# A change to a kernel

A Trainium2 kernel in raw Bass. Each change is traced through the code before it is run; then its result is given, and at the end why.

## The kernel

This version passes the check below. Parts that the changes do not touch are left out, as marked.

~~~python
import concourse.bass as bass
from concourse import mybir
from contextlib import ExitStack
P = 128
SG = 8
def network(nc, a, out, N, E):
    fp32, i32, bf16 = mybir.dt.float32, mybir.dt.int32, mybir.dt.bfloat16
    ALU, ACT = mybir.AluOpType, mybir.ActivationFunctionType
    AX = mybir.AxisListType.X
    PE_ = mybir.EngineType.PE
    SP_ = mybir.EngineType.SP
    D = a["x"].shape[1]
# ... lines 13 to 15 left out
    NR = a["L3_gnn_rule_ids"].shape[0]
    TE = -(-E // P)
    TN = -(-N // P)
    SLOTS = -(-(TE + TN - 1) // (2 * SG)) * 2 * SG
    G = SLOTS // SG
    SC = -(-SLOTS // P)
    NT = TN + 1
    assert NT % 2 == 0 and SLOTS - (TE + TN - 1) <= 1 and G % 2 == 0
    M = NT // 2
    C = NT * D
# ... lines 26 to 29 left out
    with ctx:
        def sb(name, shape, dt=fp32):
            return ctx.enter_context(nc.sbuf_tensor(name, shape, dt))
        def sem(name):
            return ctx.enter_context(nc.semaphore(name))
        def dram(name, shape, dt=fp32):
            return nc.dram_tensor(name, shape, dt, kind="Internal").ap()
        pack_d = dram("edge_pack", (TE, 4 * P), i32)
        dst_d = dram("dst_shifted", (TE + 1, P), i32)
        ea_d = dram("edge_attr_padded", (TE * P, ED))
        table0_d = dram("table0", (NT * P, R0 * D))
# ... lines 41 to 46 stand in the diff
        def early(rows_, shape, dt=fp32):
            n = 1
            for k in shape:
                n *= k
            x = flat[0:rows_, taken[0]:taken[0] + n]
            taken[0] += n
            assert taken[0] <= SLOTS * D
            if dt != fp32:
                x = x.bitcast(dt)
            if len(shape) == 1:
                return x
            names = "abcd"[:len(shape)]
            return x.rearrange(f"p ({' '.join(names)}) -> p {' '.join(names)}", **dict(zip(names, shape)))
        ident = sb("ident", [P, P])
# ... lines 61 to 66 stand in the diff
        zero_i = early(1, [P], i32)
        w0 = early(P, [R0, D])
# ... lines 69 to 73 left out
        w1c = early(P, [4, D])
# ... lines 75 to 91 left out
        def row(name):
            return rows[:, ROWS.index(name), :].unsqueeze(1).broadcast_to([P, NT, D])
# ... lines 94 to 105 left out
        drel = sb("drel", [P, SLOTS])
        idx0 = early(P, [SLOTS], i32)
        idx1 = early(P, [SLOTS], i32)
        idx3 = sb("idx3", [P, SLOTS], i32)
        seg_start = sb("seg_start", [P, SC, P])
        seg_end = sb("seg_end", [P, SC, P])
# ... lines 112 to 134 stand in the diff
        msg = sb("msg", [P, 2, SG, D])
        stage = early(P, [4, R0 * D])
        base = sb("base", [P, SC * P])
        rule_e = sb("rule_e", [P, SC * P, NR])
        pack = early(P, [SC, 4, P], i32)
# ... lines 140 to 145 stand in the diff
        tp = [ps[:, 2048:2560], ps[:, 2560:3072]]
        eb = [ps[:, 3072:3584], ps[:, 3584:4096]]
        def rows_in(t, q):
            return t.rearrange("p a b -> p (a b)")[:, q * SC * P:(q + 1) * SC * P].rearrange("p (c k) -> p c k", c=SC)
        keep_s, keep_e, open_s, open_e, f1, f2, f3 = [rows_in(t[:, :, :], q) for t, q in ((u, 0), (u, 1), (u, 2), (v, 0), (v, 1), (v, 2), (hT, 0))]
        prob = oh[:, :, :, :].rearrange("p b s k -> p (b s k)").rearrange("p (r c k) -> p r c k", r=NR, c=SC)
# ... lines 152 to 158 stand in the diff
        carry_col = sb("carry_col", [P, SC, NR])
        def products(x, w=D):
            return x.rearrange("p (q y) -> p q y", q=2)[:, :, 0:M * w].rearrange("p q (m d) -> p q m d", d=w)
        def by_parity(t):
            return t.rearrange("p (m q) d -> p q m d", q=2)
        def row2(name):
            return rows[:, ROWS.index(name), :].unsqueeze(1).unsqueeze(1).broadcast_to([P, 2, M, D])
        def tiles(x):
            return x[:, 0:C].rearrange("p (t d) -> p t d", t=NT)
        S = {}
        def s(name):
            if name not in S:
                S[name] = sem(name)
# ... lines 172 to 181 stand in the diff
            n = [nc.snap(word & ((1 << NBITS) - 1), min_val=0, max_val=NT - 1)]
            for j in range(SG - 1):
                n.append(nc.snap(n[-1] + ((word >> (NBITS + j)) & 1), min_val=0, max_val=NT - 1))
            return n
        def tables(eng, l, half):
            for b in range(4):
                half(l, 0, b, l == 0)
            with eng.Fori(1, NT // 4) as it:
                for b in range(4):
# ... lines 191 to 206 stand in the diff
        WEIGHTS = []
        def weight(dst, src):
# ... lines 209 to 231 left out
        def _(sp):
# ... lines 233 to 247 left out
            for d, w in WEIGHTS:
                sp.dma_start(d, w).then_inc(s("weights"), 16)
            sp.dma_start(ea_d[0:E, :].rearrange("(p k) d -> p (k d)", p=16), a["edge_attr_32"].rearrange("(p k) d -> p (k d)", p=16)).then_inc(s("ea_scratch"), 16)
            sp.dma_start(ea_d[E:TE * P, :].rearrange("n d -> (n d)").unsqueeze(0), zeros[0:1, :].unsqueeze(1).broadcast_to([1, (TE * P - E) * ED // 512, 512])).then_inc(s("ea_scratch"), 16)
            def table_out(l, n, b, table):
                sp.wait_ge(s("tabA"), NT * l + n + 1)
                sp.wait_ge(s("tabB"), NT * l + n + 1)
                sp.dma_start(table[bass.ds(n * P, P), :], stage[:, b, :]).then_inc(tab[b], 16)
            def tables_out(l, table):
                with sp.Fori(0, NT // 4) as it:
                    for b in range(4):
                        table_out(l, 4 * it + b, b, table)
# ... lines 260 to 280 stand in the diff
            sp.wait_ge(s("stored"), 32)
        @block.gpsimd
# ... lines 283 to 288 stand in the diff
                                    pattern=[[-1, P]], channel_multiplier=1).then_inc(s("const"), 1)
            pool.wait_ge(s("init"), INIT)
            dflat = dst_d.rearrange("t k -> (t k)")
            pool.dma_start(dflat[0:1].unsqueeze(0), fill_i[0:1, 0:1]).then_inc(s("scratch_fill"), 16)
            pool.dma_start(dflat[E + 1:(TE + 1) * P].unsqueeze(0), fill_i[0:1, 0:(TE + 1) * P - E - 1]).then_inc(s("scratch_fill"), 16)
# ... lines 294 to 296 left out
            for c in range(SC):
                n = min(P, SLOTS - c * P)
                at_ = bass.IndirectOffsetOnAxis(ap=slot_ti[0:n, c:c + 1], axis=0)
                nc.gpsimd.indirect_dma_start(pack[0:n, c, :, :].rearrange("p a k -> p (a k)"), None, pack_d[:, :], at_).then_inc(s("packed"), 16)
                nc.gpsimd.indirect_dma_start(dprev[0:n, c, :], None, dst_d[:, :], at_).then_inc(s("packed"), 16)
                nc.gpsimd.indirect_dma_start(dnext[0:n, c, :], None, dst_d[:, :], at_, element_offset=2).then_inc(s("packed"), 16)
# ... lines 303 to 325 stand in the diff
            chain = [0]
            def link(ins):
                chain[0] += 1
                ins.then_inc(s("dve"), 1)
                dve.wait_ge(s("dve"), chain[0])
# ... lines 331 to 334 left out
            V.memset(xs[:, TN - 1:NT, :], 0.0).then_inc(s("init"), 1)
            V.memset(w1c[:], 0.0).then_inc(s("init"), 1)
            V.memset(pack[:, SC - 1, :, :], 0).then_inc(s("init"), 1)
            V.memset(dprev[:, SC - 1, :], 0).then_inc(s("init"), 1)
            V.memset(dnext[:, SC - 1, :], 0).then_inc(s("init"), 1)
            V.memset(dst_rows[:, SC - 1, :], 0).then_inc(s("init"), 1)
# ... lines 341 to 347 stand in the diff
            V.tensor_tensor(reach[:], reach[:], slot_t[:], ALU.add).then_inc(s("reach"), 1)
            dve.wait_ge(s("reach_row"), 1)
# ... lines 350 to 354 left out
            V.tensor_scalar(slot_n128[:], slot_n[:], float(P), None, ALU.mult).then_inc(s("slot_t"), 1)
# ... lines 356 to 365 left out
            src_, dst_, t16, t8 = (pack[:, :, j, :] for j in range(4))
            link(V.scalar_tensor_tensor(work[0], src_, float(R0), t16, ALU.mult, ALU.add))
            link(V.tensor_copy(work[1], src_))
# ... lines 369 to 375 stand in the diff
            for seg, other in ((seg_start, dprev), (seg_end, dnext)):
# ... lines 377 to 381 left out
            dve.sem_inc(s("tables_made"), 1)
# ... lines 383 to 385 left out
            dve.sem_inc(s("wT_sb"), 1)
            sums = [0]
# ... lines 388 to 416 stand in the diff
            def table_half(l, q, b, first=False):
# ... lines 418 to 421 left out
                if l == 0:
                    V.tensor_copy(stage[:, b, 0:512], acc[:, (b % 2) * 1024:(b % 2) * 1024 + 512]).then_inc(s("tabA"), 1)
                else:
                    V.tensor_tensor(stage[:, b, :].rearrange("p (r q d) -> p r q d", q=2, d=D)[:, :, 1, :],
# ... lines 426 to 439 stand in the diff
            link(V.tensor_scalar(rcnt[:], cnt[:], 1.0, None, ALU.max))
            link(V.reciprocal(rcnt[:], rcnt[:]))
# ... lines 442 to 487 stand in the diff
            dve.wait_ge(s("rel_ps"), 1)
            dve.wait_ge(s("rule_ps"), 1)
            V.tensor_copy(ruleT[:], aux[0:D, 512:512 + NR]).then_inc(s("rule_sb"), 1)
            link(V.tensor_scalar(rel_key[:], aux[:, 0:R3 * D].rearrange("p (r d) -> p r d", r=R3), 1.0 / D, None, ALU.mult))
            link(V.tensor_tensor(rel_key[:], rel_key[:], rows[:, ROWS.index("L3_gnn_Wk_bias"), :].unsqueeze(1).broadcast_to([P, R3, D]), ALU.add))
# ... lines 493 to 525 stand in the diff
            def run_column(t, k):
# ... lines 527 to 600 left out
            V.tensor_scalar(f1[:], f1[:], 1.0 / NR, None, ALU.mult).then_inc(s("sm"), 1)
            dve.wait_ge(s("sm_ps"), steps[0] + 1)
            link(V.tensor_copy(base[:], aux[:, 0:L]))
# ... lines 604 to 627 stand in the diff
                A.activation(std[:], var[:], ACT.Sqrt).then_inc(s("std"), 1)
            def take_transposed(dest):
                for m in range(0, M, 4):
                    n = min(4, M - m)
                    act.wait_ge(s("T_ps"), moved[0] + 1)
                    A.copy(dest[:, m:m + n, :], tp[moved[0] % 2][:, 0:n * P].rearrange("p (m k) -> p m k", m=n)).then_inc(s("T_sb"), 1)
                    moved[0] += 1
            def table_half(l, q, b, first=False):
# ... lines 636 to 639 left out
                if l == 0:
                    A.copy(stage[:, b, 512:1024], acc[:, (b % 2) * 1024 + 512:(b % 2) * 1024 + 1024]).then_inc(s("tabB"), 1)
# ... lines 642 to 651 stand in the diff
            root()
# ... lines 653 to 688 stand in the diff
        @block.tensor
        def _(pe):
            T = nc.tensor
# ... lines 692 to 698 stand in the diff
            last.then_inc(s("reach_row"), 1)
            pe.wait_ge(s("slot_t"), 1)
            for c in range(SC):
                last = T.transpose(aux[0:1, 512 + c * P:512 + (c + 1) * P], slot_n[:, c:c + 1], ident[:])
            last.then_inc(s("rows_ps"), 1)
            pe.wait_ge(s("work"), 1)
            for j in range(4):
                for c in range(SC):
                    last = T.transpose(aux[:, 512 * j + c * P:512 * j + (c + 1) * P], work[j][:, c, :], ident[:])
                last.then_inc(s("work_T"), 1)
# ... lines 709 to 712 left out
            def node_transposes(src, signal, count):
                pe.wait_ge(s(signal), count)
                for m in range(0, M, 4):
                    if moved[0] >= 2:
                        pe.wait_ge(s("T_sb"), moved[0] - 1)
                    for j in range(m, min(M, m + 4)):
                        last = T.transpose(tp[moved[0] % 2][:, (j - m) * P:(j - m + 1) * P], src[:, 2 * j:2 * j + 2, :].rearrange("p t d -> p (t d)"), ident[:])
# ... lines 720 to 731 left out
            def table_ps(l, n):
# ... lines 733 to 737 left out
                at_ = (n % 2) * 1024
                if l == 0:
                    for r in range(2):
                        last = T.matmul(acc[:, at_ + 512 * r:at_ + 512 * r + 512], lhs, w0[hf].rearrange("p r d -> p (r d)")[:, 512 * r:512 * r + 512], start=True, stop=True)
                else:
                    T.matmul(acc[:, at_:at_ + 512], lhs, wr3[hf].rearrange("p r d -> p (r d)"), start=True, stop=True)
                    last = T.matmul(acc[:, at_ + 512:at_ + 512 + D], lhs, wk1[hf], start=True, stop=True)
                last.then_inc(s("tab_ps"), 1)
# ... lines 746 to 748 left out
            def sum_into_nodes(b, n, rows_, counts=False):
                for j in range(SG):
                    last = T.matmul(acc[:, bass.ds(n[j] * D, D)], oh[:, b, j, :], rows_[:, j, :], start=False, stop=True, skip_group_check=True)
                    if counts:
# ... lines 753 to 774 stand in the diff
                table_ps(0, n)
# ... lines 776 to 786 left out
            node_products((acc, D, [(hT, w1ab[:, 0, :])]), (aux, D, [(hT, w1ab[:, 1, :])]))
# ... lines 788 to 830 stand in the diff
            node_products((acc, D, [(hT, w3[:, 0, :]), (uT, w3[:, 1, :])]))
# ... lines 832 to 835 left out
            for r in range(R3):
                last = T.matmul(aux[:, r * D:(r + 1) * D], rel_sum[0:D, r:r + 1].broadcast_to([D, P]), wk2[:], start=True, stop=True)
            last.then_inc(s("rel_ps"), 1)
            pe.wait_ge(s("rule_rows"), 16)
            T.matmul(aux[0:D, 512:512 + NR], rule_rows[:], ident[0:NR, 0:NR], start=True, stop=True).then_inc(s("rule_ps"), 1)
            pe.wait_ge(s("rule_sb"), 1)
            T.matmul(aux[:, 1024:1024 + NR], wk3[:].rearrange("p q d -> p (q d)"), ruleT[:], start=True, stop=True).then_inc(s("rule_ps"), 1)
# ... lines 843 to 846 left out
            pe.wait_ge(s("qn"), 3)
            for n in range(NT):
# ... lines 849 to 872 stand in the diff
                    T.transpose(acc[:, r * SC * P + c * P:r * SC * P + (c + 1) * P], rule_e[:, c * P:(c + 1) * P, r], ident[:])
                for e in range(2):
                    at_ = 512 + e * SC * P + c * P
                    last = T.transpose(aux[0:NR, at_:at_ + P], row_keep[:, e, c, :], ident[:])
            last.then_inc(s("sm_ps"), 1)
            for j, n in enumerate((1, 1, NR, NR)):
                pe.wait_ge(s("sm"), 2 * j + 2)
                for c in range(SC):
                    last = T.transpose(aux[0:n, 512 + c * P:512 + (c + 1) * P], row_end[:, c, 0:n], ident[:])
                last.then_inc(s("sm_ps"), 1)
                pe.wait_ge(s("sm"), 2 * j + 3)
                for c in range(SC):
                    at_ = c * P + j % 2
                    last = T.matmul(aux[:, 1024 + c * NR:1024 + (c + 1) * NR], carry[:, at_:at_ + P], ident[0:NR, 0:NR], start=True, stop=True)
                last.then_inc(s("sm_ps"), 1)
            pe.wait_ge(s("sm"), 10)
            for c in range(SC):
                last = T.transpose(aux[:, c * P:(c + 1) * P], f1[:, c, :], ident[:])
            last.then_inc(s("sm_ps"), 1)
            clear_sums()
            with pe.Fori(0, G // 2) as it:
# ... lines 894 to 900 stand in the diff
       "L2_gnn_w1", "L2_gnn_b1", "L2_gnn_w2", "L2_gnn_b2", "L2_gnn_w3", "L2_gnn_b3", "L2_gnn_w4", "L2_gnn_b4", "L2_gnn_gamma", "L2_gnn_beta",
       "L3_gnn_rule_ids", "L3_gnn_W_r", "L3_gnn_Wq_w", "L3_gnn_Wq_bias", "L3_gnn_Wk_w", "L3_gnn_Wk_bias", "L3_gnn_rule_emb", "L3_gnn_bias",
# ... lines 903 to 914 left out
~~~

## The check

Each version is built for the chip and then run in the instruction-level simulator with its race detector on. The run must end, and the outputs must be finite and agree with the reference within bounds. A version can fail by a data race, a semaphore race, a deadlock, NaN or inf, wrong values, a read of memory that it has not written, or a refusal by the build. The simulator fills memory that was never written with NaN and refuses most reads of bytes that still belong to an earlier tile.

## Change 1, to the kernel above

~~~diff
--- before.py
+++ after.py
@@ -41,6 +41,7 @@
         table1_d = dram("table1", (NT * P, D))
         table2_d = dram("table2", (NT * P, D))
         table3_d = dram("table3", (NT * P, R3 * 2 * D))
+        drel_d = dram("slot_node", (SLOTS, P), bf16)
         values = sb("values", [P, SLOTS, D])
         flat = values[:, :, :].rearrange("p s d -> p (s d)")
         taken = [0]
@@ -61,6 +62,8 @@
         ident_h = sb("ident_h", [P, P], bf16)
         iota_n = sb("iota_n", [P, P])
         iota_slot = sb("iota_slot", [P, SC])
+        iota_p = sb("iota_p", [P, 1])
+        carry_room = sb("carry_room", [P, 3 * SC * P])
         zeros = sb("zeros", [P, 512])
         ones = sb("ones", [P, 1])
         fill_i = early(1, [2 * P], i32)
@@ -112,23 +115,24 @@
         valid = sb("valid", [P, SC, P])
         xs = sb("xs", [P, NT, D])
         h = sb("h", [P, NT, D])
-        u = sb("u", [P, NT, D])
-        v = sb("v", [P, NT, D])
+        uvT = sb("uvT", [P, 3 * C])
+        u = uvT[:, 0:C].rearrange("p (t d) -> p t d", d=D)
+        v = uvT[:, C:2 * C].rearrange("p (t d) -> p t d", d=D)
+        hT = uvT[:, 2 * C:3 * C].rearrange("p (m k) -> p m k", k=P)
         mean = sb("mean", [P, NT])
         var = sb("var", [P, NT])
         std = sb("std", [P, NT])
         cnt = sb("cnt", [P, NT])
         rcnt = sb("rcnt", [P, NT])
-        hT = sb("hT", [P, M, P])
         uT = early(P, [M, P])
         qn = sb("qn", [P, 3, NT, D + NR], bf16)
-        idx_ring = sb("idx_ring", [P, 2, SG], i32)
-        got = sb("got", [P, 2, SG, 2 * D])
-        got1 = [got[:, b, :, :].rearrange("p s d -> p (s d)")[:, 0:SG * D].rearrange("p (s d) -> p s d", s=SG) for b in range(2)]
+        RING = 4
+        got1 = early(P, [RING, SG, D])
+        got3 = uvT[:, 0:RING * SG * 2 * D].rearrange("p (b s d) -> p b s d", b=RING, s=SG)
         oh = sb("oh", [P, 2, SG, P])
         oh_bytes = sb("oh_bytes", [P, 2 * SG * P])
         half = SG * P
-        ohb = oh_bytes[:, 0:half].bitcast(bf16).rearrange("p (b s k) -> p b s k", b=2, s=SG)
+        drow = oh_bytes[:, 0:half].bitcast(bf16).rearrange("p (b s k) -> p b s k", b=2, s=SG)
         ohT = oh_bytes[:, half:2 * half].bitcast(bf16).rearrange("p (b s k) -> p b s k", b=2, s=SG)
         ea = early(P, [2, SG * ED])
         eaT = early(P, [2, 2, P])
@@ -140,6 +144,7 @@
         dprev = early(P, [SC, P], i32)
         dnext = early(P, [SC, P], i32)
         work = [early(P, [SC, P]) for _ in range(4)]
+        drel_rows = early(P, [SC, P // 2]).bitcast(bf16)
         ps = ctx.enter_context(nc.psum_tensor("ps", [P, 4096], fp32))
         acc = ps[:, 0:2048]
         aux = ps[:, 2048:4096]
@@ -152,7 +157,7 @@
         total = oh_bytes[:, :].rearrange("p (r c k) -> p r c k", r=NR, c=SC)
         row_keep = sb("row_keep", [P, 2, SC, NR])
         row_end = sb("row_end", [P, SC, NR])
-        idle = got[:, :, :, :].rearrange("p b s d -> p (b s d)")
+        idle = carry_room[:, :]
         carry_keep = idle[0:NR, 0:2 * SC * P].rearrange("r (e l) -> r e l", e=2)
         carry_pen = idle[0:1, 2 * SC * P:3 * SC * P]
         carry = msg[:, :, :, :].rearrange("p b s d -> p (b s d)")[0:NR, 0:SC * P + 1]
@@ -172,10 +177,13 @@
             return S[name]
         for name in ("init", "const", "scratch", "x_in", "weights", "dst_in", "dve"):
             s(name)
-        gat = [s("gathered0"), s("gathered1")]
+        gat = [s(f"gathered{b}") for b in range(RING)]
+        drows = [s("drow_in0"), s("drow_in1")]
         eas = [s("ea_in0"), s("ea_in1")]
         tab = [s(f"table_out{b}") for b in range(4)]
         INIT = 11
+        NB = G // RING
+        assert G % RING == 0
         def slot_tiles(engine, g):
             word = nc.values_load(n_row[0:1, bass.ds(g, 1)], engines=[engine], min_val=0, max_val=(1 << (NBITS + SG - 1)) - 1,
                                   skip_runtime_bounds_check_because="counted on the chip from the destinations")
@@ -191,16 +199,14 @@
                     half(l, it, b)
             for n in range(NT // 4 * 4, NT):
                 half(l, n // 4, n % 4)
-        def skewed(eng, before, after):
-            before(0, 0)
-            with eng.Fori(0, G // 2 - 1) as it:
-                before(it, 1)
-                after(it, 0)
-                before(it + 1, 0)
-                after(it, 1)
-            before(G // 2 - 1, 1)
-            after(G // 2 - 1, 0)
-            after(G // 2 - 1, 1)
+        def groups(eng, step):
+            with eng.Fori(0, NB - 1) as it:
+                for b in range(RING):
+                    step(RING * it + b, b, G)
+            for b in range(RING):
+                step(RING * (NB - 1) + b, b, RING - b)
+        def landed(eng, l, g, b):
+            eng.wait_ge(gat[b], (l * NB + 1) * PER + (g - b) * (PER // RING))
         NW = 0
         block = ctx.enter_context(nc.Block())
         PER = SG * 16
@@ -260,21 +266,33 @@
                 for n in range(NT // 4 * 4, NT):
                     table_out(l, n, n % 4, table)
             tables_out(0, table0_d)
-            for l, (src_, table) in enumerate(((h, table1_d), (u, table2_d))):
+            sp.wait_ge(s("work"), 1)
+            sp.dma_start(drel_d[0:(SC - 1) * P, :].rearrange("(c p) k -> p c k", p=P), drel_rows[:, 0:SC - 1, :]).then_inc(s("drel_out"), 16)
+            sp.dma_start(drel_d[(SC - 1) * P:SLOTS, :], drel_rows[0:SLOTS - (SC - 1) * P, SC - 1, :]).then_inc(s("drel_out"), 16)
+            sp.wait_ge(s("drel_out"), 32)
+            for l, (src_, table) in enumerate(((h[:], table1_d), (u, table2_d))):
                 sp.wait_ge(s("plain_table"), l + 1)
-                sp.dma_start(table.rearrange("(t p) d -> p t d", p=P), src_[:]).then_inc(s("plain_table_out"), 16)
+                sp.dma_start(table.rearrange("(t p) d -> p t d", p=P), src_).then_inc(s("plain_table_out"), 16)
             def ea_in(g, b):
                 n = slot_tiles(SP_, g)
                 t = [nc.snap(g * SG + j - n[j], min_val=0, max_val=TE - 1) for j in range(SG)]
                 sp.wait_ge(s("eaT_ps"), g + 1)
                 for j in range(SG):
                     sp.dma_start(ea[:, b, j * ED:(j + 1) * ED], ea_d[bass.ds(t[j] * P, P), :]).then_inc(eas[b], 16)
+            def drow_in(k, g, b):
+                sp.wait_ge(s("ohT"), k * G + g + 1)
+                sp.dma_start(drow[:, b], drel_d[bass.ds(g * SG, SG), :].rearrange("t k -> (t k)").unsqueeze(0).broadcast_to([P, SG * P])
+                             .rearrange("p (s k) -> p s k", s=SG)).then_inc(drows[b], 16)
             sp.wait_ge(s("ea_scratch"), 32)
             sp.wait_ge(s("n_row"), 1)
             with sp.Fori(0, G // 2) as it:
                 for b in range(2):
+                    drow_in(0, 2 * it + b, b)
                     ea_in(2 * it + b, b)
             tables_out(1, table3_d)
+            with sp.Fori(0, G // 2) as it:
+                for b in range(2):
+                    drow_in(1, 2 * it + b, b)
             sp.wait_ge(s("x_done"), 1)
             sp.dma_start(out[0:(TN - 1) * P, :].rearrange("(t p) d -> p t d", p=P), xs[:, 0:TN - 1, :]).then_inc(s("stored"), 16)
             sp.dma_start(out[(TN - 1) * P:N, :], xs[0:NLAST, TN - 1, :]).then_inc(s("stored"), 16)
@@ -283,6 +301,7 @@
         def _(pool):
             nc.gpsimd.iota(iota_n[:], pattern=[[1, P]], base=0, channel_multiplier=0, allow_small_or_imprecise_dtypes=True).then_inc(s("const"), 1)
             nc.gpsimd.iota(iota_slot[:], pattern=[[P, SC]], base=0, channel_multiplier=1, allow_small_or_imprecise_dtypes=True).then_inc(s("const"), 1)
+            nc.gpsimd.iota(iota_p[:], pattern=[[1, 1]], base=0, channel_multiplier=1, allow_small_or_imprecise_dtypes=True).then_inc(s("const"), 1)
             nc.gpsimd.memset(ident[:], 0.0).then_inc(s("ident0"), 1)
             pool.wait_ge(s("ident0"), 1)
             nc.gpsimd.affine_select(out=ident[:], in_=ident[:], compare_op=ALU.not_equal, fill=1.0, base=0,
@@ -303,23 +322,31 @@
             pool.wait_ge(s("weights"), NW)
             nc.gpsimd.indirect_dma_start(rule_rows[:], None, a["L3_gnn_rule_emb"][:, :],
                                          bass.IndirectOffsetOnAxis(ap=rule_ids[:, 0:1], axis=0)).then_inc(s("rule_rows"), 16)
-            def gather(l, table, dest):
-                with pool.Fori(0, G // 2) as it:
-                    for b in range(2):
-                        pool.wait_ge(s("idx"), l * G + 2 * it + b + 1)
-                        pool.sem_inc(s("gathers_begun"), 1)
-                        for j in range(SG):
-                            nc.gpsimd.indirect_dma_start(dest(b, j), None, table, bass.IndirectOffsetOnAxis(ap=idx_ring[:, b, j:j + 1], axis=0)).then_inc(gat[b], 16)
+            def gather(l, g, table, dest, idx):
+                b = g % RING
+                for j in range(SG):
+                    at_ = bass.IndirectOffsetOnAxis(ap=idx[:, g * SG + j:g * SG + j + 1], axis=0)
+                    nc.gpsimd.indirect_dma_start(dest[:, b, j, :], None, table, at_).then_inc(gat[b], 16)
+            pool.wait_ge(s("tables_made"), 1)
             for b in range(4):
                 pool.wait_ge(tab[b], 16 * len(range(b, NT, 4)))
-            gather(0, table0_d.rearrange("n (r d) -> (n r) d", d=D), lambda b, j: got1[b][:, j, :])
-            pool.wait_ge(s("plain_table_out"), 16)
-            gather(1, table1_d[:, :], lambda b, j: got1[b][:, j, :])
-            pool.wait_ge(s("plain_table_out"), 32)
-            gather(2, table2_d[:, :], lambda b, j: got1[b][:, j, :])
+            for g in range(G):
+                if g >= RING:
+                    pool.wait_ge(s("used"), g - RING + 3)
+                gather(0, g, table0_d.rearrange("n (r d) -> (n r) d", d=D), got1, idx0)
+            for l, table in ((1, table1_d), (2, table2_d)):
+                pool.wait_ge(s("plain_table_out"), 16 * l)
+                for g in range(G):
+                    if g >= RING:
+                        pool.wait_ge(s("used"), l * G + g - RING + 3)
+                    gather(l, g, table[:, :], got1, idx1)
             for b in range(4):
                 pool.wait_ge(tab[b], 32 * len(range(b, NT, 4)))
-            gather(3, table3_d.rearrange("n (r d) -> (n r) d", d=2 * D), lambda b, j: got[:, b, j, :])
+            for g in range(G):
+                if g >= RING:
+                    pool.wait_ge(s("scored"), g - RING + 3)
+                    pool.wait_ge(s("values"), g - RING + 1)
+                gather(3, g, table3_d.rearrange("n (r d) -> (n r) d", d=2 * D), got3, idx3)
         @block.vector
         def _(dve):
             V = nc.vector
@@ -341,7 +368,7 @@
             V.memset(base[:, SLOTS:], 0.0).then_inc(s("init"), 1)
             link(V.memset(rule_e[:, SLOTS:, :], 0.0))
             dve.wait_ge(s("dst_in"), 32)
-            dve.wait_ge(s("const"), 3)
+            dve.wait_ge(s("const"), 4)
             link(V.tensor_scalar(reach_i[:], dst_rows[:, :, P - 1], 7, None, ALU.arith_shift_right))
             link(V.tensor_tensor(reach[:], reach_i[:], iota_slot[:], ALU.add))
             link(V.tensor_scalar(slot_t[:], iota_slot[:], float(TE - 1), 1e6, ALU.is_ge, ALU.mult))
@@ -369,7 +396,7 @@
             link(V.scalar_tensor_tensor(work[2], src_, float(R3), t8, ALU.mult, ALU.add))
             for c in range(SC):
                 link(V.tensor_scalar(work[3][:, c, :], dst_[:, c, :], slot_n128[:, c:c + 1], None, ALU.subtract))
-            dve.sem_inc(s("work"), 1)
+            V.tensor_copy(drel_rows, work[3]).then_inc(s("work"), 1)
             link(V.tensor_scalar(valid[:], work[3], 0.0, None, ALU.is_ge))
             link(V.tensor_scalar(seg_start[:], work[3], float(P - 1), None, ALU.is_le))
             link(V.tensor_tensor(valid[:], valid[:], seg_start[:], ALU.mult))
@@ -388,29 +415,27 @@
             def normed(x, name=None):
                 link(V.tensor_reduce(mean[:], x, AX, ALU.add))
                 link(V.tensor_scalar(mean[:], mean[:], 1.0 / D, None, ALU.mult))
-                link(V.tensor_tensor(v[:], x, mean[:].unsqueeze(2).broadcast_to([P, NT, D]), ALU.subtract))
-                link(V.tensor_tensor(u[:], v[:], v[:], ALU.mult))
-                link(V.tensor_reduce(var[:], u[:], AX, ALU.add))
+                link(V.tensor_tensor(v, x, mean[:].unsqueeze(2).broadcast_to([P, NT, D]), ALU.subtract))
+                link(V.tensor_tensor(u, v, v, ALU.mult))
+                link(V.tensor_reduce(var[:], u, AX, ALU.add))
                 V.tensor_scalar(var[:], var[:], 1.0 / D, EPS, ALU.mult, ALU.add).then_inc(s("var"), 1)
                 sums[0] += 1
                 dve.wait_ge(s("std"), sums[0])
                 link(V.reciprocal(std[:], std[:]))
             def pre_norm():
                 normed(xs[:])
-                V.scalar_tensor_tensor(h[:], v[:], 0.0, std[:].unsqueeze(2).broadcast_to([P, NT, D]), ALU.max, ALU.mult).then_inc(s("h"), 1)
-            def build_onehots(l, g, b):
-                dests = [ohb] * (l in (2, 3)) + [oh] * (l != 3)
-                for dest in dests:
-                    last = V.tensor_tensor(dest[:, b], iota_n[:].unsqueeze(1).broadcast_to([P, SG, P]),
-                                           drel[:, bass.ds(g * SG, SG)].unsqueeze(2).broadcast_to([P, SG, P]), ALU.is_equal)
-                last.then_inc(s("oh"), 1)
+                V.scalar_tensor_tensor(h[:], v, 0.0, std[:].unsqueeze(2).broadcast_to([P, NT, D]), ALU.max, ALU.mult).then_inc(s("h"), 1)
+            def onehots(g, b):
+                V.tensor_tensor(oh[:, b], iota_n[:].unsqueeze(1).broadcast_to([P, SG, P]),
+                                drel[:, bass.ds(g * SG, SG)].unsqueeze(2).broadcast_to([P, SG, P]), ALU.is_equal).then_inc(s("oh"), 1)
+            def onehots_T(k, g, b):
+                dve.wait_ge(drows[b], (k * G // 2 + 1) * 16 + (g - b) * 8)
+                V.tensor_scalar(ohT[:, b], drow[:, b], iota_p[:, 0:1], None, ALU.is_equal).then_inc(s("ohT"), 1)
             def three_parts(x, rest, cols, signal):
                 link(V.tensor_copy(qn[:, 0, :, cols], x))
                 link(V.tensor_tensor(rest, x, qn[:, 0, :, cols], ALU.subtract))
                 link(V.tensor_copy(qn[:, 1, :, cols], rest))
                 V.tensor_tensor(qn[:, 2, :, cols], rest, qn[:, 1, :, cols], ALU.subtract).then_inc(s(signal), 1)
-            def stage_indices(idx, g, b):
-                V.tensor_copy(idx_ring[:, b, :], idx[:, bass.ds(g * SG, SG)]).then_inc(s("idx"), 1)
             dve.wait_ge(s("x_in"), 32)
             pre_norm()
             evens = [0]
@@ -426,14 +451,14 @@
                                     acc[:, (b % 2) * 1024 + 512:(b % 2) * 1024 + 512 + D].unsqueeze(1).broadcast_to([P, R3, D]),
                                     rel_key[:], ALU.add).then_inc(s("tabA"), 1)
             tables(dve, 0, table_half)
-            def simple_loop(l, idx):
+            def simple_loop(l):
                 with dve.Fori(0, G // 2) as it:
                     for b in range(2):
                         g = 2 * it + b
                         dve.wait_ge(s("used"), l * G + g + 1)
-                        stage_indices(idx, g, b)
-                        build_onehots(l, g, b)
-            simple_loop(0, idx0)
+                        onehots(g, b)
+            dve.sem_inc(s("ohT"), 2)
+            simple_loop(0)
             dve.wait_ge(s("used"), 2 + G)
             link(V.tensor_tensor(xs[:], xs[:], tiles(acc), ALU.add))
             link(V.tensor_copy(cnt[:], acc[:, C:C + NT]))
@@ -442,46 +467,49 @@
             pre_norm()
             dve.wait_ge(s("h"), 2)
             dve.sem_inc(s("plain_table"), 1)
-            simple_loop(1, idx1)
+            simple_loop(1)
             dve.wait_ge(s("used"), 2 + 2 * G)
-            V.tensor_tensor(u[:], tiles(acc), rcnt[:].unsqueeze(2).broadcast_to([P, NT, D]), ALU.mult).then_inc(s("u"), 1)
+            V.tensor_tensor(u, tiles(acc), rcnt[:].unsqueeze(2).broadcast_to([P, NT, D]), ALU.mult).then_inc(s("u"), 1)
             dve.wait_ge(s("node_mm"), 1 * M)
-            link(V.tensor_tensor(by_parity(u[:]), products(acc), row2("L1_gnn_b_l"), ALU.add))
-            V.tensor_scalar(v[:], u[:], 0.0, None, ALU.min).then_inc(s("elu_in"), 1)
-            link(V.scalar_tensor_tensor(u[:], u[:], 0.0, xs[:], ALU.max, ALU.add))
+            link(V.tensor_tensor(by_parity(u), products(acc), row2("L1_gnn_b_l"), ALU.add))
+            V.tensor_scalar(v, u, 0.0, None, ALU.min).then_inc(s("elu_in"), 1)
+            link(V.scalar_tensor_tensor(u, u, 0.0, xs[:], ALU.max, ALU.add))
             dve.wait_ge(s("elu_exp"), 1)
-            link(V.scalar_tensor_tensor(xs[:], v[:], -1.0, u[:], ALU.add, ALU.add))
+            link(V.scalar_tensor_tensor(xs[:], v, -1.0, u, ALU.add, ALU.add))
             pre_norm()
             dve.wait_ge(s("node_mm"), 2 * M)
-            V.tensor_copy(by_parity(u[:]), products(acc)).then_inc(s("plain_table"), 1)
-            link(V.tensor_tensor(by_parity(v[:]), products(aux), row2("L2_gnn_b1"), ALU.add))
-            three_parts(v[:], v[:], slice(0, D), "qn")
-            def before2(k, b):
-                g = 2 * k + b
+            V.tensor_copy(by_parity(u), products(acc)).then_inc(s("plain_table"), 1)
+            link(V.tensor_tensor(by_parity(v), products(aux), row2("L2_gnn_b1"), ALU.add))
+            three_parts(v, v, slice(0, D), "qn")
+            def before2(g, b):
+                dve.wait_ge(s("eb_ps"), g + 1)
+                onehots_T(0, g, b)
                 dve.wait_ge(s("used"), 2 * G + g + 1)
-                stage_indices(idx1, g, b)
-                build_onehots(2, g, b)
-            def after2(k, b):
-                g = 2 * k + b
-                dve.wait_ge(s("eb_ps"), g + 1)
-                dve.wait_ge(gat[b], 2 * (G // 2) * PER + (k + 1) * PER)
-                V.tensor_tensor(got1[b], eb[b].rearrange("p (s d) -> p s d", s=SG), got1[b], ALU.add).then_inc(s("edge_sum"), 1)
-            skewed(dve, before2, after2)
+                onehots(g, b)
+            def step2(g, b, left):
+                if left > 1:
+                    before2(g + 1, (b + 1) % 2)
+                dve.wait_ge(s("eb_ps"), g + 3)
+                landed(dve, 2, g, b)
+                V.tensor_tensor(got1[:, b], eb[b % 2].rearrange("p (s d) -> p s d", s=SG), got1[:, b], ALU.add).then_inc(s("edge_sum"), 1)
+            dve.sem_inc(s("edge_sum"), 1)
+            before2(0, 0)
+            groups(dve, step2)
             dve.wait_ge(s("used"), 2 + 3 * G)
-            V.tensor_copy(u[:], tiles(acc)).then_inc(s("u"), 1)
+            V.tensor_copy(u, tiles(acc)).then_inc(s("u"), 1)
             dve.wait_ge(s("node_mm"), 3 * M)
-            link(V.tensor_tensor(v[:], cnt[:].unsqueeze(2).broadcast_to([P, NT, D]), row("L2_gnn_b2"), ALU.mult))
-            V.tensor_tensor(by_parity(u[:]), by_parity(v[:]), products(acc), ALU.add).then_inc(s("u"), 1)
+            link(V.tensor_tensor(v, cnt[:].unsqueeze(2).broadcast_to([P, NT, D]), row("L2_gnn_b2"), ALU.mult))
+            V.tensor_tensor(by_parity(u), by_parity(v), products(acc), ALU.add).then_inc(s("u"), 1)
             dve.wait_ge(s("node_mm"), 4 * M)
-            V.tensor_tensor(by_parity(v[:]), products(acc), row2("L2_gnn_b3"), ALU.add).then_inc(s("silu_in"), 1)
+            V.tensor_tensor(by_parity(v), products(acc), row2("L2_gnn_b3"), ALU.add).then_inc(s("silu_in"), 1)
             dve.wait_ge(s("node_mm"), 5 * M)
             link(V.tensor_tensor(by_parity(h[:]), by_parity(h[:]), products(acc), ALU.add))
             link(V.tensor_tensor(h[:], h[:], row("L2_gnn_b4"), ALU.add))
             normed(h[:])
-            link(V.tensor_tensor(v[:], v[:], std[:].unsqueeze(2).broadcast_to([P, NT, D]), ALU.mult))
-            link(V.tensor_tensor(v[:], v[:], row("L2_gnn_gamma"), ALU.mult))
-            link(V.tensor_tensor(v[:], v[:], row("L2_gnn_beta"), ALU.add))
-            link(V.tensor_tensor(xs[:], xs[:], v[:], ALU.add))
+            link(V.tensor_tensor(v, v, std[:].unsqueeze(2).broadcast_to([P, NT, D]), ALU.mult))
+            link(V.tensor_tensor(v, v, row("L2_gnn_gamma"), ALU.mult))
+            link(V.tensor_tensor(v, v, row("L2_gnn_beta"), ALU.add))
+            link(V.tensor_tensor(xs[:], xs[:], v, ALU.add))
             pre_norm()
             dve.wait_ge(s("weights"), NW)
             V.tensor_reduce(rel_sum[:], wr3[:], AX, ALU.add).then_inc(s("rel_sum"), 1)
@@ -493,33 +521,31 @@
             dve.wait_ge(s("rule_ps"), 2)
             V.tensor_copy(key_rule[:], aux[:, 1024:1024 + NR]).then_inc(s("rule_sb"), 1)
             dve.wait_ge(s("node_mm"), 6 * M)
-            link(V.tensor_tensor(by_parity(u[:]), products(acc), row2("L3_gnn_Wq_bias"), ALU.add))
+            link(V.tensor_tensor(by_parity(u), products(acc), row2("L3_gnn_Wq_bias"), ALU.add))
             dve.sem_inc(s("u"), 1)
-            three_parts(u[:], v[:], slice(0, D), "qn")
+            three_parts(u, v, slice(0, D), "qn")
             dve.wait_ge(s("node_mm"), 7 * M)
             dve.wait_ge(s("qn"), 2)
             link(V.tensor_copy(by_parity(v[:, :, 0:NR]), products(acc, NR)))
             three_parts(v[:, :, 0:NR], v[:, :, 0:NR], slice(D, D + NR), "qn")
             tables(dve, 1, table_half)
-            def before3(k, b):
-                g = 2 * k + b
-                dve.wait_ge(s("values"), g + 1)
-                dve.wait_ge(s("scored"), g + 1)
-                dve.wait_ge(s("used"), 3 * G + g + 1)
-                stage_indices(idx3, g, b)
-                build_onehots(3, g, b)
-            def after3(k, b):
-                g = 2 * k + b
+            def before3(g, b):
                 dve.wait_ge(s("qr_ps"), g + 1)
-                dve.wait_ge(gat[b], 3 * (G // 2) * PER + (k + 1) * PER)
+                onehots_T(1, g, b)
+            def step3(g, b, left):
+                if left > 1:
+                    before3(g + 1, (b + 1) % 2)
+                dve.wait_ge(s("qr_ps"), g + 3)
+                landed(dve, 3, g, b)
                 for q in range(2):
-                    qr = acc[:, (2 * b + q) * 512:(2 * b + q) * 512 + 4 * (D + NR)].rearrange("p (s d) -> p s d", s=4)
+                    qr = acc[:, (2 * (b % 2) + q) * 512:(2 * (b % 2) + q) * 512 + 4 * (D + NR)].rearrange("p (s d) -> p s d", s=4)
                     V.tensor_copy(rule_e[:, bass.ds(g * SG + 4 * q, 4), :], qr[:, :, D:D + NR])
-                    V.tensor_tensor(msg[:, b, 4 * q:4 * q + 4, :], qr[:, :, 0:D], got[:, b, 4 * q:4 * q + 4, D:2 * D], ALU.mult).then_inc(s("prod"), 1)
+                    V.tensor_tensor(msg[:, b % 2, 4 * q:4 * q + 4, :], qr[:, :, 0:D], got3[:, b, 4 * q:4 * q + 4, D:2 * D], ALU.mult).then_inc(s("prod"), 1)
                 dve.wait_ge(s("prod"), 2 * (g + 1))
-                V.tensor_reduce(base[:, bass.ds(g * SG, SG)], msg[:, b], AX, ALU.add).then_inc(s("scored"), 1)
+                V.tensor_reduce(base[:, bass.ds(g * SG, SG)], msg[:, b % 2], AX, ALU.add).then_inc(s("scored"), 1)
             dve.sem_inc(s("scored"), 2)
-            skewed(dve, before3, after3)
+            before3(0, 0)
+            groups(dve, step3)
             flat3 = lambda t: t.rearrange("p c k -> p (c k)")
             L = SC * P
             BIG = 1e38
@@ -604,24 +630,21 @@
             with dve.Fori(0, G // 2) as it:
                 for b in range(2):
                     g = 2 * it + b
-                    dve.wait_ge(s("used"), 4 * G + g + 1)
-                    build_onehots(4, g, b)
+                    dve.wait_ge(s("used"), 3 * G + g + 1)
+                    onehots(g, b)
                     V.tensor_tensor(msg[:, b], values[:, bass.ds(g * SG, SG), :],
                                     base[:, bass.ds(g * SG, SG)].unsqueeze(2).broadcast_to([P, SG, D]), ALU.mult).then_inc(s("weighed"), 1)
-            dve.wait_ge(s("used"), 2 + 5 * G)
+            dve.wait_ge(s("used"), 2 + 4 * G)
             link(V.tensor_tensor(h[:], tiles(acc), row("L3_gnn_bias"), ALU.add))
             normed(h[:])
-            link(V.tensor_tensor(v[:], v[:], std[:].unsqueeze(2).broadcast_to([P, NT, D]), ALU.mult))
-            link(V.tensor_tensor(v[:], v[:], row("L3_gnn_ln_g"), ALU.mult))
-            link(V.tensor_tensor(v[:], v[:], row("L3_gnn_ln_b"), ALU.add))
-            V.scalar_tensor_tensor(xs[:], v[:], 0.0, xs[:], ALU.max, ALU.add).then_inc(s("x_done"), 1)
+            link(V.tensor_tensor(v, v, std[:].unsqueeze(2).broadcast_to([P, NT, D]), ALU.mult))
+            link(V.tensor_tensor(v, v, row("L3_gnn_ln_g"), ALU.mult))
+            link(V.tensor_tensor(v, v, row("L3_gnn_ln_b"), ALU.add))
+            V.scalar_tensor_tensor(xs[:], v, 0.0, xs[:], ALU.max, ALU.add).then_inc(s("x_done"), 1)
         @block.scalar
         def _(act):
             A = nc.scalar
             roots, moved = [0], [0]
-            act.sem_inc(s("ohT_sb"), 2)
-            act.sem_inc(s("eaT_sb"), 1)
-            act.sem_inc(s("values"), 2)
             def root():
                 roots[0] += 1
                 act.wait_ge(s("var"), roots[0])
@@ -642,10 +665,6 @@
                 else:
                     A.copy(stage[:, b, :].rearrange("p (r q d) -> p r q d", q=2, d=D)[:, :, 0, :],
                            acc[:, (b % 2) * 1024:(b % 2) * 1024 + 512].rearrange("p (r d) -> p r d", d=D)).then_inc(s("tabB"), 1)
-            def onehots_T(l, g, b):
-                for q in range(2):
-                    act.wait_ge(s("ohT_ps"), 2 * ((l - 2) * G + g) + q + 1)
-                    A.copy(ohT[:, b, 4 * q:4 * q + 4, :], tp[q].bitcast(bf16)[:, 0:4 * P].rearrange("p (s k) -> p s k", s=4)).then_inc(s("ohT_sb"), 1)
             root()
             take_transposed(hT)
             tables(act, 0, table_half)
@@ -653,36 +672,36 @@
             take_transposed(hT)
             take_transposed(uT)
             act.wait_ge(s("elu_in"), 1)
-            A.activation(v[:], v[:], ACT.Exp).then_inc(s("elu_exp"), 1)
+            A.activation(v, v, ACT.Exp).then_inc(s("elu_exp"), 1)
             root()
             take_transposed(hT)
-            def before2(k, b):
-                g = 2 * k + b
-                onehots_T(2, g, b)
+            def take_ea(g, b):
                 act.wait_ge(s("eaT_ps"), g + 3)
-                A.copy(eaT[:, b], tp[0][:, 0:2 * P].rearrange("p (q k) -> p q k", q=2)).then_inc(s("eaT_sb"), 1)
-            def after2(k, b):
-                g = 2 * k + b
-                act.wait_ge(s("edge_sum"), g + 1)
-                A.activation(msg[:, b], got1[b], ACT.Silu).then_inc(s("silu"), 1)
-            skewed(act, before2, after2)
+                act.wait_ge(s("eb_ps"), g + 1)
+                A.copy(eaT[:, b % 2], tp[b % 2][:, 0:2 * P].rearrange("p (q k) -> p q k", q=2)).then_inc(s("eaT_sb"), 1)
+            def step2(g, b, left):
+                if left > 2:
+                    take_ea(g + 2, b)
+                act.wait_ge(s("edge_sum"), g + 2)
+                act.wait_ge(s("used"), 2 * G + g + 1)
+                A.activation(msg[:, b % 2], got1[:, b], ACT.Silu).then_inc(s("silu"), 1)
+            take_ea(0, 0)
+            take_ea(1, 1)
+            groups(act, step2)
             take_transposed(uT)
             take_transposed(uT)
             act.wait_ge(s("silu_in"), 1)
-            A.activation(u[:], v[:], ACT.Silu).then_inc(s("u"), 1)
+            A.activation(u, v, ACT.Silu).then_inc(s("u"), 1)
             take_transposed(uT)
             root()
             root()
             take_transposed(hT)
             take_transposed(uT)
             tables(act, 1, table_half)
-            def before3(k, b):
-                onehots_T(3, 2 * k + b, b)
-            def after3(k, b):
-                g = 2 * k + b
-                act.wait_ge(gat[b], 3 * (G // 2) * PER + (k + 1) * PER)
-                A.copy(values[:, bass.ds(g * SG, SG), :], got[:, b, :, 0:D]).then_inc(s("values"), 1)
-            skewed(act, before3, after3)
+            def step3(g, b, left):
+                landed(act, 3, g, b)
+                A.copy(values[:, bass.ds(g * SG, SG), :], got3[:, b, :, 0:D]).then_inc(s("values"), 1)
+            groups(act, step3)
             act.wait_ge(s("exp_in"), 1)
             A.activation(prob, prob, ACT.Exp, scale=float(D) ** -0.5).then_inc(s("exp_out"), 1)
             root()
@@ -692,7 +711,9 @@
             moved, mms = [0], [0]
             pe.sem_inc(s("used"), 2)
             pe.sem_inc(s("eaT_ps"), 2)
-            pe.wait_ge(s("const"), 3)
+            pe.sem_inc(s("eb_ps"), 2)
+            pe.sem_inc(s("qr_ps"), 2)
+            pe.wait_ge(s("const"), 4)
             pe.wait_ge(s("reach"), 1)
             for c in range(SC):
                 last = T.matmul(aux[:, c * P:(c + 1) * P], reach[:, c:c + 1].broadcast_to([P, P]), ident[:], start=True, stop=True)
@@ -753,22 +774,12 @@
                         last = T.matmul(acc[:, bass.ds(n[j] + C, 1)], oh[:, b, j, :], ones[:], start=False, stop=True, skip_group_check=True)
                 last.then_inc(s("used"), 1)
             def gathered_sums(l):
-                with pe.Fori(0, G // 2) as it:
-                    for b in range(2):
-                        g = 2 * it + b
-                        n = slot_tiles(PE_, g)
-                        pe.wait_ge(s("oh"), l * G + g + 1)
-                        pe.wait_ge(gat[b], l * (G // 2) * PER + (it + 1) * PER)
-                        sum_into_nodes(b, n, got1[b], counts=(l == 0))
-            def onehots_T(l, g, b):
-                pe.wait_ge(s("oh"), l * G + g + 1)
-                if l == 2:
-                    pe.wait_ge(s("eaT_sb"), g + 1)
-                for q in range(2):
-                    pe.wait_ge(s("ohT_sb"), 2 * ((l - 2) * G + g) + q + 1)
-                    for j in range(4):
-                        last = T.transpose(tp[q].bitcast(bf16)[:, j * P:(j + 1) * P], ohb[:, b, 4 * q + j, :], ident_h[:])
-                    last.then_inc(s("ohT_ps"), 1)
+                def step(g, b, left):
+                    n = slot_tiles(PE_, g)
+                    pe.wait_ge(s("oh"), l * G + g + 1)
+                    landed(pe, l, g, b)
+                    sum_into_nodes(b % 2, n, got1[:, b], counts=(l == 0))
+                groups(pe, step)
             pe.wait_ge(s("wT_sb"), 1)
             node_transposes(h, "h", 1)
             for n in range(NT):
@@ -788,43 +799,36 @@
             pe.wait_ge(s("plain_table"), 2)
             pe.wait_ge(s("qn"), 1)
             clear_sums()
-            def before2(k, b):
-                g = 2 * k + b
-                onehots_T(2, g, b)
-                pe.wait_ge(eas[b], (k + 1) * PER)
-                pe.wait_ge(s("ohT_sb"), 2 * g + 3)
+            def ea_T(g, b):
+                pe.wait_ge(eas[b % 2], PER + (g - b % 2) * (PER // 2))
                 for q in range(2):
-                    last = T.transpose(tp[0][:, q * P:(q + 1) * P], ea[:, b, q * P:(q + 1) * P], ident[:])
+                    last = T.transpose(tp[b % 2][:, q * P:(q + 1) * P], ea[:, b % 2, q * P:(q + 1) * P], ident[:])
                 last.then_inc(s("eaT_ps"), 1)
-            def scatter2(k, b):
-                g = 2 * k + b
+            def edges2(g, b):
                 n = slot_tiles(PE_, g)
-                pe.wait_ge(s("silu"), g + 1)
-                sum_into_nodes(b, n, msg[:, b])
-            def edges2(k, b):
-                g = 2 * k + b
-                n = slot_tiles(PE_, g)
-                pe.wait_ge(s("ohT_sb"), 2 * (g + 1) + 2)
-                pe.wait_ge(s("eaT_sb"), g + 2)
+                pe.wait_ge(s("ohT"), g + 3)
+                pe.wait_ge(s("eaT_sb"), g + 1)
                 for q in range(2):
-                    T.matmul(eb[b][:, 256 * q:256 * q + 256], eaT[:, b, q, :], w1c.rearrange("p s d -> p (s d)"), start=True, stop=False, skip_group_check=True)
+                    T.matmul(eb[b % 2][:, 256 * q:256 * q + 256], eaT[:, b % 2, q, :], w1c.rearrange("p s d -> p (s d)"), start=True, stop=False, skip_group_check=True)
                     for j in range(4 * q, 4 * q + 4):
                         for part in range(3):
-                            last = T.matmul(eb[b][:, j * D:(j + 1) * D], ohT[:, b, j, :], qn[:, part, bass.ds(n[j], 1), 0:D].rearrange("p t d -> p (t d)"), start=False, stop=True, skip_group_check=True)
+                            last = T.matmul(eb[b % 2][:, j * D:(j + 1) * D], ohT[:, b % 2, j, :], qn[:, part, bass.ds(n[j], 1), 0:D].rearrange("p t d -> p (t d)"), start=False, stop=True, skip_group_check=True)
                 last.then_inc(s("eb_ps"), 1)
-            before2(0, 0)
+            def step2(g, b, left):
+                if left > 2:
+                    pe.wait_ge(s("eaT_sb"), g + 1)
+                    ea_T(g + 2, b + 2)
+                if left > 1:
+                    pe.wait_ge(s("edge_sum"), g + 1)
+                    edges2(g + 1, b + 1)
+                n = slot_tiles(PE_, g)
+                pe.wait_ge(s("oh"), 2 * G + g + 1)
+                pe.wait_ge(s("silu"), g + 1)
+                sum_into_nodes(b % 2, n, msg[:, b % 2])
+            ea_T(0, 0)
+            ea_T(1, 1)
             edges2(0, 0)
-            with pe.Fori(0, G // 2 - 1) as it:
-                before2(it, 1)
-                scatter2(it, 0)
-                edges2(it, 1)
-                before2(it + 1, 0)
-                scatter2(it, 1)
-                edges2(it + 1, 0)
-            before2(G // 2 - 1, 1)
-            scatter2(G // 2 - 1, 0)
-            edges2(G // 2 - 1, 1)
-            scatter2(G // 2 - 1, 1)
+            groups(pe, step2)
             node_transposes(u, "u", 2)
             node_products((acc, D, [(uT, w2)]))
             node_transposes(u, "u", 3)
@@ -849,24 +853,20 @@
                 table_ps(1, n)
             pe.wait_ge(s("tabA"), 2 * NT)
             pe.wait_ge(s("tabB"), 2 * NT)
-            with pe.Fori(0, G // 2) as it:
-                for b in range(2):
-                    g = 2 * it + b
-                    onehots_T(3, g, b)
-                    n = slot_tiles(PE_, g)
-                    pe.wait_ge(s("scored"), g + 1)
-                    pe.wait_ge(s("values"), g + 1)
-                    for q in range(2):
-                        pe.wait_ge(s("ohT_sb"), 2 * (G + g) + q + 3)
-                        for j in range(4):
-                            at_ = (2 * b + q) * 512 + j * (D + NR)
-                            for part in range(3):
-                                last = T.matmul(acc[:, at_:at_ + D + NR], ohT[:, b, 4 * q + j, :], qn[:, part, bass.ds(n[4 * q + j], 1), :].rearrange("p t d -> p (t d)"),
-                                                start=(part == 0), stop=(part == 2))
-                    last.then_inc(s("qr_ps"), 1)
-                    pe.sem_inc(s("used"), 1)
+            def step3(g, b, left):
+                n = slot_tiles(PE_, g)
+                pe.wait_ge(s("scored"), g + 1)
+                pe.wait_ge(s("ohT"), G + g + 3)
+                for q in range(2):
+                    for j in range(4):
+                        at_ = (2 * (b % 2) + q) * 512 + j * (D + NR)
+                        for part in range(3):
+                            last = T.matmul(acc[:, at_:at_ + D + NR], ohT[:, b % 2, 4 * q + j, :], qn[:, part, bass.ds(n[4 * q + j], 1), :].rearrange("p t d -> p (t d)"),
+                                            start=(part == 0), stop=(part == 2))
+                last.then_inc(s("qr_ps"), 1)
+            groups(pe, step3)
             pe.wait_ge(s("sm"), 1)
-            pe.wait_ge(s("values"), 2 + G)
+            pe.wait_ge(s("values"), G)
             for c in range(SC):
                 T.transpose(aux[:, c * P:(c + 1) * P], base[:, c * P:(c + 1) * P], ident[:])
                 for r in range(NR):
@@ -894,7 +894,7 @@
                 for b in range(2):
                     g = 2 * it + b
                     n = slot_tiles(PE_, g)
-                    pe.wait_ge(s("oh"), 4 * G + g + 1)
+                    pe.wait_ge(s("oh"), 3 * G + g + 1)
                     pe.wait_ge(s("weighed"), g + 1)
                     sum_into_nodes(b, n, msg[:, b])
 INS = ["x", "src", "dst", "edge_attr_32", "edge_type_16", "edge_type_8", "L0_gnn_weight", "L1_gnn_W_l", "L1_gnn_b_l", "L1_gnn_W_r",
~~~

### Trace

1. The hunks, in order:
- `drel_d`: DRAM `[SLOTS, P]` in bf16.
- `iota_p` is `[P, 1]`. `carry_room` is `[P, 3*SC*P]` and takes over `idle`, which was part of `got`.
- `u`, `v` and `hT` become views of `uvT`. `got1` has 4 slots in the early area; `got3` is a 4-slot view of `uvT`; `idx_ring` is gone. `ohb` becomes `drow`; `drel_rows` is new.
- Semaphores: `gat` has four members, `drows` two, and `ohT` replaces `ohT_ps`/`ohT_sb`. `groups` and `landed` replace `skewed`.
- SP: stores `drel_rows`, then broadcasts it into `drow` for layers 2 and 3.
- Pool: gathers read `idx0`, `idx1` and `idx3` directly, behind `used`, `scored` and `values`.
- DVE, ACT and PE loops are rewritten; seeds and later `used`/`oh` counts are changed.

2. Shapes. `stage` splits as r, q=2, d=D and one tile pair is transposed as 128 columns, so D = 64. `prob` maps 2048 columns to NR*SC*128, so NR*SC = 16. `got3` needs 4*8*128 = 4096 columns of 3*C. `rows_in(u, 2)` needs C >= 3*SC*P. With SC = 4 that is C >= 1536 and 3*C >= 4608, which covers 4096. N and E are not printed, so `G % RING` and the early total cannot be formed. Outside the early area 8 KiB of `got` leaves and 6 KiB of `carry_room` arrives at SC = 4, so SBUF does not grow.

3. Do bf16 slot numbers stay exact? `V.tensor_copy(drel_rows, work[3])` rounds integers. Those from 0 to 127 are exact, negatives stay negative, and values above 256 cannot round down to 127 or less. `ohT` compares with `iota_p`, a `[P, 1]` fp32 scalar, which the Trainium skill allows at its own dtype. The scalar's iota is covered by `const` >= 4. The copy increments `work`, SP waits for `work` 1, stores, and waits for `drel_out` 32 before any broadcast. Closed.

4. `drow` and `ohT`. `dve.sem_inc(s("ohT"), 2)` seeds 2. `drow_in(0, g, b)` waits for g+1: g=0 and g=1 go at once, and g=2 needs 3, which is `onehots_T` of group 0. The DVE threshold for g=2, b=0 is 16+16 = 32, two DMAs. At g=G-1, b=1 it is 16+(G-2)*8 = 8G, which is G/2 DMAs. Layer 3 starts at (G/2+1)*16. Each reissue follows the reader, so no two DMAs in flight share a semaphore. PE waits for `ohT` >= g+3, exactly group g. `ohT` is rewritten after `eb_ps` >= g+1, edges of g-2. Closed.

5. Layer 2 on PE. `ea_T(g + 2, b + 2)` for b=3 uses ring 1. With g+2 = 5 the wait is PER + 4*PER/2 = 3*PER, the third load of slot 1. `tp[b % 2]` is rewritten after `eaT_sb` >= g+1, the ACT copy of group g. `edges2(g+1)` waits for `edge_sum` >= g+1, seed 1 plus adds through g-1, the last reader of that `eb` bank. In the tail, `left` is 4, 3, 2, 1: `ea_T` runs twice more and `edges2` three times, ending at group G-1. ACT `take_ea(g+2)` waits for `eb_ps` >= g+3, edges of group g. It sits before PE's scatter of g, so there is no cycle.

6. Is there a cycle through SP, where `drow_in(g)` precedes `ea_in(g)`? PE step g needs ea g+2, so SP needs `ohT` >= g+3, which is `onehots_T` of g. DVE makes it in step g-1 after `eb_ps` >= g+1, edges of g-2, and after finishing step g-2. The latter wants `eb_ps` >= g+1 again and a gather. PE issues edges of g-2 in step g-3. No cycle.

7. Gathers. For layer 0, g=4, `used` >= 3 is seed 2 plus scatter 0. For layer 2, `used` >= 2G+g-1 is the scatter of g-4, which follows the SiLU read. `landed` for l=1, g=5, b=1 is (NB+1)*PER + 4*32 = (NB+2)*PER, matching the issues on `gat[1]`. First groups of layers 1 and 2 follow `plain_table_out`, itself behind `used` 2+G and 2+2G. For `idx0`, Pool waits for `tables_made`; the lines before that increment are left out.

8. Layer 3 start. `got3` overwrites `u`, `v` and `hT`. PE waits for `qn` 3 before the table matmuls, so the splits of `u` and `v` are complete. Tables leave through `tabA`/`tabB`, and Pool waits for every `tab[b]` at its final count. The `hT` matmuls are then over. Closed.

9. Layer 3 middle, g=4. Pool waits for `scored` >= 3 (seed 2 plus group 0) and `values` >= 1, one ACT copy. DVE's write to `msg[:, b % 2]` follows `qr_ps` >= g+3, whose matmuls waited for `scored` >= g+1, the reduction of g-2. PE waits for `ohT` >= G+g+3. All close. Later counts `3 * G + g + 1` and `2 + 4 * G` agree with the removed layer-3 `used` increments, and `oh` likewise.

10. Layer 3 end: who still reads `got3` when `u` and `v` are reused? ACT copies `got3[:, b, :, 0:D]` and increments `values`. DVE's last step waits for `qr_ps`, `gat[3]` and `prod`. None comes from an ACT copy of G-4 to G-1: Pool's gather of G-1 waited only for `values` >= G-4, copies 0 to G-5. DVE formerly waited on `values` in `before3`; that wait is gone.

11. The mask buffers are `keep_s = u[:, 0:SC*P]`, then `keep_e`, `open_s` and `open_e`, with `f1` to `f3` behind them. With SC = 4, `keep_s` covers ring slot 0, entries 0 to 3, and `open_s` lies in slot 1. Their writers are in lines left out. Is there an order through PE? PE runs `pe.wait_ge(s("sm"), 1)` and only then `pe.wait_ge(s("values"), G)`, so only DVE work behind `sm_ps` is ordered after the ACT copies. PE's first transposes read `row_keep`, so DVE fills that before `sm` 1. If it comes from the `keep`/`open` masks, those writes run before anything tells DVE that ACT has read `got3`. Before the change `u` and `got` were separate, so early writes were safe; the `values` wait then protected `idle`, inside `got`, written later. Now `idle` has a room of its own and the masks alias the gathered rows.

12. Could an unseen DVE wait close it? An unchanged wait for 2+G would never be met, since `act.sem_inc(s("values"), 2)` is removed and the total is G. The printed lines show no closing wait. Separate engines have no order without a semaphore, as the Trainium skill's architecture overview states.

13. Weighing. The counts, rings and tails hold. The exposed place is the end of layer 3: DVE's segment masks in `u`/`v` against ACT's last four reads of `got3`. It depends on unprinted writers running before `sm` 1, which `row_keep` makes likely. The forecast is a data race, with a pass possible if every mask write follows `sm_ps`.

Verdict before the run: it fails with a data race (chance of passing: 42 in 100).

### Result

The version failed with a data race.

~~~text
RaceCondition: Single-core race (core 0)
WRITE(uvT) without proper synchronization with prior op READ(uvT) which is Activation instruction #248, but this WRITE is only synchronized with Activation instructions through #247.
Prior Instruction I-7341 : ACT TensorCopy wait:S[gathered0]>=6656 out=[dt.float32@values_set+24576:[[26624, 128], [1, 512]]] in=[dt.float32@uvT_set:[[4992, 128], [128, 8], [1, 64]]]  update:S[values]++1
Current Instruction I-6717 : DVE TensorScalarPtr out=[dt.float32@uvT_set:[[4992, 128], [1, 512]]] in=[dt.float32@seg_start_set:[[512, 128], [1, 512]], -1, 1] op0=AluOpType.mult reverse0=False op1=AluOpType.add reverse1=False apply_transpose=False is_tensor_scalar_addr=False is_scalar_tensor_tensor=False is_tensor_tensor_scan=False negate_second_output=False  update:S[dve]++1
~~~

## Trying a fix

Steps 10 and 11 found this. ACT #248 copies ring slot 0 of `got3` (6656 = 52 * 128, so g = 48 = G-4). DVE I-6717 writes `uvT` columns 0 to 511, `keep_s`. DVE needs `values` at G before any mask write, right after its loop.

~~~diff
--- before.py
+++ after.py
@@ -547,4 +547,5 @@
             before3(0, 0)
             groups(dve, step3)
+            dve.wait_ge(s("values"), G)
             flat3 = lambda t: t.rearrange("p c k -> p (c k)")
             L = SC * P
~~~

`values` is now raised only by the G ACT copies, so G means that all of them have read `got3`. One wait covers every mask and `f1` to `f3`. ACT's copies wait only for `gat`, whose last gathers need `scored` and `values` counts reached earlier, so no cycle is added. The remaining risk is a second fault in the left-out segment lines or in the weighing pass; the printed counts there agree. Chance of passing: 85 in 100.

The patched version passed the check.

The run confirms that the one wait closes the race and that no second fault stood behind it in the simulator; the patched version was not run on a chip. It cures the fault and keeps all of the change. It also holds whatever DVE work follows its loop, part of it in left-out lines, behind ACT's last copy. No other printed place needs mending. No run tested a single hunk alone, so none is proven by itself.

## Why change 1 failed

A write through one view of a buffer must be ordered after the last read that another engine makes of the same bytes through another view. DVE's loop waits do not give that order: through Pool's `values` wait, `gat[b]` covers ACT's copies only up to group G-5. Before the change `u` and `got` were separate buffers, so an early mask write met no reader.

A chip could be harmed too: the Trainium skill's overview says that engines run in parallel and unsynchronised access to one memory is a real hazard. A late ACT copy would put mask values into `values`. Not run.

The trace in hindsight. Steps 10 and 11 decided it, and both hold. Recounted: `G % RING` is 0 with G = 52; the row of `uvT` is 4992 = 3*1664, so C = 1664, above the 1536 needed, and 4096 columns fit. The mask writers stand in left-out lines; step 11 inferred an early write from `row_keep`, and step 12 rested on the printed lines only. The first result settles both, and the pass of the patched version shows that the missing order was the only fault the check found. The early area's total stays unformed from the lines printed, though the build accepted it.

To carry over. When separate buffers become views of one allocation that share bytes, list for each view the last reader and the last writer on every other engine and find the wait that orders them before the next write through the other view, above all where a removed loop body held such a wait.
